# A change to a kernel

A Trainium2 kernel in raw Bass. Each change is traced through the code before it is run; then its result is given, and at the end why.

## The inputs

From the reference program:

~~~python
kernel_name = 'mk_macaron_d2_jaxref_r4_e5dcd2'
~~~

The reference program's inputs, by name, type and shape:

~~~text
L0_attn_x: float32 [4, 1024, 256]
L0_attn_Wq: float32 [256, 256]
L0_attn_Wk: float32 [256, 256]
L0_attn_Wv: float32 [256, 256]
L0_ffn_w_gate: float32 [16, 256]
L0_ffn_w1_e: float32 [16, 128, 256]
L0_ffn_w3_e: float32 [16, 128, 256]
L0_ffn_w2_e: float32 [16, 256, 128]
L0_ffn_w1_s: float32 [256, 256]
L0_ffn_w3_s: float32 [256, 256]
L0_ffn_w2_s: float32 [256, 256]
L1_attn_Wq: float32 [256, 256]
L1_attn_Wk: float32 [256, 256]
L1_attn_Wv: float32 [256, 256]
L1_attn_Wo: float32 [256, 256]
L1_attn_rel: float32 [16, 129]
L1_attn_ln_gamma: float32 [256]
L1_attn_ln_beta: float32 [256]
L1_ffn_weight: float32 [256, 256]
L1_ffn_bias: float32 [256]
~~~

## The kernel

This version passes the check below. Parts that the changes do not touch are left out, as marked.

~~~python
import numpy as np
import concourse.bass as bass
from concourse import mybir
from contextlib import ExitStack
F32 = mybir.dt.float32
F32R = mybir.dt.float32r
BF16 = mybir.dt.bfloat16
U32 = mybir.dt.uint32
ALU = mybir.AluOpType
ACT = mybir.ActivationFunctionType
AXIS = mybir.AxisListType
P = 128
BATCH, SEQ, D = 4, 1024, 256
KD = D // P
BT = SEQ // P
NT = BATCH * BT
CT = 4
CH = CT * P
NCH = NT // CT
E, F = 16, 128
NG, EG = 4, 4
TOP_G, TOP_E = 2, 4
NX = E + 2
HEADS, DH, REL = 16, 16, 128
HG = 4
NHG = HEADS // HG
HP = HG - 1
MQ = 32
BLK, FP6_MAX = 32, 7.5
LN_EPS = 1e-5
BANK = 512
MASKED = -1e30
LOWEST = -3e38
SLOTS = [(0, 0), (0, 1), (0, 2), (1, 0), (1, 1), (2, 0)]
RUNS = [(0, 3), (3, 2), (5, 1)]
KS_ROWS = DH * len(SLOTS)
MROWS = 3
RL = 3 * P
ROUND_EVEN = 1.5 * 2.0 ** 20
ROUND_ODD = ROUND_EVEN + 0.125
class Sem:
    def __init__(self, handle):
        self.handle, self.value = handle, 0
    def on(self, instruction, by=1):
        self.value += by
        instruction.then_inc(self.handle, by)
        return self, self.value
    def dma(self, instruction):
        return self.on(instruction, 16)
class Waiter:
    def __init__(self, engine):
        self.engine, self.seen = engine, {}
    def wait(self, *marks):
        for sem, value in marks:
            if self.seen.get(sem, 0) < value:
                self.engine.wait_ge(sem.handle, value)
                self.seen[sem] = value
class Bank:
    def __init__(self, ap):
        self.ap, self.free = ap, []
def macaron(nc, x_d, wg_d, w1_d, w3_d, w2_d, aq_d, ak_d, av_d, fw_d, fb_d, lq_d, lk_d, lv_d, lo_d,
# ... lines 62 to 64 left out
    def sb(stack, name, shape, dt=F32):
        uid[0] += 1
        return stack.enter_context(nc.sbuf_tensor(f"{name}_{uid[0]}", shape, dt))
    sems = {}
    def S(name):
        if name not in sems:
            sems[name] = Sem(ctx.enter_context(nc.semaphore(name)))
        return sems[name]
    pe_i, act_i, dve_i, pool_i, sp_i = nc.tensor, nc.scalar, nc.vector, nc.gpsimd, nc.sync
    PE, ACTE, DVE, POOL, SP = (Waiter(e) for e in (pe_i, act_i, dve_i, pool_i, sp_i))
    with ctx:
        psum = ctx.enter_context(nc.psum_tensor("psum", [P, 8, BANK], F32))
        def fence():
            s = S("fence")
            for e in (pe_i, act_i, dve_i, pool_i, sp_i):
                mark = s.on(e.drain())
            for w in (PE, ACTE, DVE, POOL, SP):
                w.wait(mark)
        X = sb(ctx, "x", [P, NT, D])
        ident = sb(ctx, "ident", [P, P])
        identb = sb(ctx, "identb", [P, P], BF16)
        def load_x(b):
            return S(f"x_in{b}").dma(sp_i.dma_start(X[:, b * BT:(b + 1) * BT, :],
                                                    x_d[b].rearrange("(t p) d -> p t d", p=P)))
        x_in = [load_x(0)]
        z = S("const").on(pool_i.memset(ident[:, :], 0.0))
        POOL.wait(z)
        z = S("const").on(pool_i.affine_select(out=ident[:, :], in_=ident[:, :], compare_op=ALU.not_equal,
                                               fill=1.0, base=0, pattern=[[-1, P]], channel_multiplier=1))
        POOL.wait(z)
        ident_ok = S("const").on(pool_i.tensor_copy(identb[:, :], ident[:, :]))
        PE.wait(ident_ok)
        def split(stack, name, shape):
            return sb(stack, name + "_hi", shape, F32R), sb(stack, name + "_lo", shape, F32R)
        def split_weight(stage, hi, lo, loaded, by_dve=False):
            ACTE.wait(loaded)
            m = S("w_hi").on(act_i.activation(hi, stage, ACT.Copy))
            if by_dve:
                DVE.wait(m, loaded)
                return S("w_lo_dve").on(dve_i.tensor_tensor(lo, stage, hi.bitcast(F32), ALU.subtract))
            POOL.wait(m, loaded)
            return S("w_lo").on(pool_i.tensor_tensor(lo, stage, hi.bitcast(F32), ALU.subtract))
        def three(out, a, b, first, last, ai, bi):
            (ah, al), (bh, bl) = a, b
            pe_i.matmul(out, ai(ah), bi(bh), start=first, stop=False)
            pe_i.matmul(out, ai(ah), bi(bl), start=False, stop=False)
            return pe_i.matmul(out, ai(al), bi(bh), start=False, stop=last)
        class Moments:
            def __init__(self, stack):
                self.stats = sb(stack, "stats", [P, CT, 6])
                self.mv = sb(stack, "mean_var", [P, NT, 2])
                self.ve, self.sd, self.r, self.t, self.rstd, self.rstd2, self.minus_mean = (
                    sb(stack, name, [P, NT]) for name in (
                        "var_eps", "std", "recip", "newton", "rstd", "rstd2", "minus_mean"))
                self.collected = []
            def collect(self, t0, n, after):
                DVE.wait(*after, *self.collected)
                for t in range(n):
                    m = S("ln").on(dve_i.bn_stats(self.stats[:, t, :], X[:, t0 + t, :]))
                DVE.wait(m)
                for t in range(n):
                    m = S("ln").on(dve_i.bn_aggr(self.mv[:, t0 + t, :], self.stats[:, t, :]))
                self.collected = [m]
            def roots(self, t0, n):
                at = slice(t0, t0 + n)
                DVE.wait(*self.collected)
                S("ln").on(dve_i.tensor_scalar(self.minus_mean[:, at], self.mv[:, at, 0], -1.0, None, ALU.mult))
                m = S("ln").on(dve_i.tensor_scalar(self.ve[:, at], self.mv[:, at, 1], LN_EPS, None, ALU.add))
                yield from self.rsqrt(at, self.rstd, m)
            def second_roots(self):
                at = slice(0, NT)
                DVE.wait(self.ok)
                m = S("ln").on(dve_i.tensor_tensor(self.ve[:, :], self.mv[:, :, 1], self.rstd[:, :], ALU.mult))
                DVE.wait(m)
                m = S("ln").on(dve_i.tensor_tensor(self.ve[:, :], self.ve[:, :], self.rstd[:, :], ALU.mult))
                DVE.wait(m)
                m = S("ln").on(dve_i.tensor_scalar(self.ve[:, :], self.ve[:, :], LN_EPS, None, ALU.add))
                yield from self.rsqrt(at, self.rstd2, m)
            def rsqrt(self, at, out, m):
                def dv(ins):
                    m = S("ln").on(ins)
                    DVE.wait(m)
                    return m
# ... lines 148 to 158 left out
            def norm(self, c, dst, free):
                DVE.wait(self.ok, *free)
                for t in range(CT):
                    tt = c * CT + t
                    m = S("ln").on(dve_i.tensor_scalar(dst[:, t, :], X[:, tt, :], self.mv[:, tt, 0:1],
                                                       self.rstd[:, tt:tt + 1], ALU.subtract, ALU.mult))
                return m
        moments = Moments(ctx)
        def turn(src, dst, bank_of, ready, free):
# ... lines 168 to 181 left out
            turn.done = m
            turn.read = S("turned"), S("turned").value
        def run(gen):
            for _ in gen:
                pass
        def routing_tables(stack):
            pick = sb(stack, "pick", [3 * E, E, P], BF16)
            lower = sb(stack, "lower", [P, E, E])
            glower = sb(stack, "glower", [P, NG, NG])
            z = S("zero_dve").on(dve_i.memset(pick[:, :, :], 0.0))
            POOL.wait(z)
            for part in range(3):
                z = S("zero_pool").on(pool_i.affine_select(
                    out=pick[:, :, :], in_=pick[:, :, :], compare_op=ALU.not_equal, fill=1.0,
                    base=-part * E, pattern=[[-1, E], [0, P]], channel_multiplier=1))
                POOL.wait(z)
            z = S("zero_dve").on(dve_i.memset(lower[:, :, :], 1.0))
            z2 = S("zero_dve").on(dve_i.memset(glower[:, :, :], 1.0))
            POOL.wait(z, z2)
            z = S("zero_pool").on(pool_i.affine_select(
                out=lower[:, :, :], in_=lower[:, :, :], compare_op=ALU.is_gt, fill=0.0,
                base=0, pattern=[[1, E], [-1, E]], channel_multiplier=0))
            z = S("zero_pool").on(pool_i.affine_select(
                out=glower[:, :, :], in_=glower[:, :, :], compare_op=ALU.is_gt, fill=0.0,
                base=0, pattern=[[1, NG], [-1, NG]], channel_multiplier=0))
            return pick, lower, glower, z
        def moe(ready, fresh, tables):
            pick, lower, glower, const_ok = tables
            with ExitStack() as st:
# ... lines 211 to 213 left out
                def next_bank():
                    at[0] += 1
                    return banks[(at[0] - 1) % 6]
# ... lines 217 to 251 left out
                def load_gate():
                    m = S("wg_in").dma(sp_i.dma_start(gate_stage[:, :, :], wg_d))
                    ACTE.wait(wg_zero)
                    POOL.wait(wg_zero)
                    w_ready["g"] = split_weight(gate_stage[:, :, :], wg[0][:, :, 0:E], wg[1][:, :, 0:E], m)
                def load(src, dst, key):
# ... lines 258 to 270 left out
                for half in wg:
                    z = S("zero_pool").on(pool_i.memset(half[:, :, :].bitcast(F32), 0.0))
                wg_zero = z
                def load_pair(e):
                    cols = slice(e * F, (e + 2) * F)
                    load(w1_d[:, :, cols], [w[:, :, cols] for w in w1], ("1", e // 2))
                    load(w3_d[:, :, cols], [w[:, :, cols] for w in w3], ("3", e // 2))
                    load(w2_d[:, e:e + 2, :], [w[:, e:e + 2, :] for w in w2], ("2", e // 2))
# ... lines 279 to 282 left out
                def dv(ins):
                    m = S("route").on(ins)
                    DVE.wait(m)
                    return m
                def ranks(out, val, low, n, ge_, gt_):
                    mine = val.unsqueeze(3).to_broadcast([P, CT, n, n])
                    other = val.unsqueeze(2).to_broadcast([P, CT, n, n])
                    dve_i.tensor_tensor(ge_, other, mine, ALU.is_ge).then_inc(S("route").handle, 1)
                    S("route").value += 1
                    dv(dve_i.tensor_tensor(gt_, other, mine, ALU.is_gt))
                    dv(dve_i.tensor_tensor(ge_, ge_, low.unsqueeze(1).to_broadcast([P, CT, n, n]), ALU.mult))
                    dv(dve_i.tensor_tensor(ge_, ge_, gt_, ALU.max))
                    return dv(dve_i.tensor_reduce(out, ge_, AXIS.X, ALU.add))
# ... lines 296 to 375 left out
                ORDER = list(range(E, NX)) + list(range(E))
# ... lines 377 to 395 left out
                def up(n):
# ... lines 397 to 418 left out
                    hi = S("h_hi").on(act_i.activation(hs[j][0][:, :], h[j][:, :], ACT.Copy))
                    POOL.wait(hi, *hs_free[j])
                    lo = S("h_lo").on(pool_i.tensor_tensor(hs[j][1][:, :], h[j][:, :],
                                                           hs[j][0][:, :].bitcast(F32), ALU.subtract))
                    h_free[j] = [lo]
# ... lines 424 to 445 left out
                def finish(c):
                    PE.wait(done_of[c])
                    for t2 in range(CT // 2):
# ... lines 449 to 459 left out
                        bank.free = [m]
                    ot_free[:] = [(S("back"), S("back").value)]
                    finished[c] = m
                if not fresh:
                    run(moments.roots(0, NT))
                first = prepare(0)
                for _ in range(3 if fresh else 1):
                    next(first)
                load_gate()
                load_pair(ORDER[0])
# ... lines 470 to 472 left out
                while xt_ok[0] is None:
                    next(first)
                prep = first
                for n in range(NCH * NX):
# ... lines 477 to 488 left out
                    up(n)
                    next(prep, None)
                    if n - 1 in pending:
                        down(n - 1)
# ... lines 493 to 496 left out
                    if place < 3:
                        next(prep, None)
                down(NCH * NX - 1)
                finish(NCH - 1)
# ... lines 501 to 503 left out
        def attention_wide(ready):
            with ExitStack() as st:
# ... lines 506 to 511 left out
                def split_weights():
                    for stage, dst, m in zip(stages, (wq, wk, wv), w_in):
                        w_ok[len(w_ok)] = split_weight(stage[:, :, :], dst[0][:, :, :], dst[1][:, :, :], m)
                        yield
# ... lines 516 to 533 left out
                def next_single():
                    at[0] += 1
                    return singles[(at[0] - 1) % 8]
                def project(b, bank_of):
                    par = b % 2
                    for c in range(SEQ // CH):
                        ch = slice(c * CH, (c + 1) * CH)
                        normed = moments.norm(b * BT // CT + c, xn, list(ready[b]) + xn_free)
                        yield
                        yield from turn(xn, xt, bank_of, normed, xt_free)
                        xn_free[:] = [turn.read]
                        turned = turn.done
                        if b == 0 and c == 0:
                            run(split_weights())
                        PE.wait(turned, *w_ok.values())
                        for w, dst, scale in ((wq, qt[par], D ** -0.5), (wk, kt[par], 1.0)):
                            for o in range(KD):
                                bank = bank_of()
                                PE.wait(*bank.free)
                                for k in range(KD):
                                    ins = three(bank.ap, w, xt, k == 0, k == KD - 1,
                                                lambda a: a[:, k, o * P:(o + 1) * P], lambda a: a[:, k, :])
                                m = S("proj").on(ins)
                                ACTE.wait(m, *proj_free[par])
                                hi = S("p_hi").on(act_i.activation(dst[0][:, o, ch], bank.ap, ACT.Copy, scale=scale))
                                DVE.wait(hi)
                                m = S("p_lo").on(dve_i.scalar_tensor_tensor(
                                    out=dst[1][:, o, ch], in0=bank.ap, scalar=scale,
                                    in1=dst[0][:, o, ch].bitcast(F32), op0=ALU.mult, op1=ALU.subtract))
                                bank.free = [m]
                                yield
                        for t2 in range(CT // 2):
                            bank = bank_of()
                            PE.wait(*bank.free)
                            for t in range(2):
                                tt = 2 * t2 + t
                                for k in range(KD):
                                    ins = three(bank.ap[:, t * D:(t + 1) * D], xt, wv, k == 0, k == KD - 1,
                                                lambda a: a[:, k, tt * P:(tt + 1) * P], lambda a: a[:, k, :])
                            m = S("proj").on(ins)
                            xt_free[:] = [m]
                            ACTE.wait(m, *proj_free[par])
                            dst = [a[:, c * CT + 2 * t2:c * CT + 2 * t2 + 2, :].rearrange("p t d -> p (t d)")
                                   for a in v[par]]
                            hi = S("p_hi").on(act_i.activation(dst[0], bank.ap, ACT.Copy))
                            DVE.wait(hi)
                            m = S("p_lo").on(dve_i.tensor_tensor(dst[1], bank.ap, dst[0].bitcast(F32), ALU.subtract))
                            bank.free = [m]
                            yield
                    qkv_ok[b] = m
# ... lines 584 to 645 left out
                def beside():
                    next(proj, None)
                scores(0, beside)
                for n in range(NT):
# ... lines 650 to 658 left out
                    if i == 0:
                        if b:
                            proj_free[(b + 1) % 2] = [(S("pv"), S("pv").value)]
                        proj = project(b + 1, lambda: proj_bank) if b + 1 < BATCH else iter(())
                        beside()
# ... lines 664 to 668 left out
        class Quantize:
            def __init__(self, stack, n):
                self.n, self.nb = n, n * D // BLK
                self.amax, self.scale, self.inv = (sb(stack, s, [P, self.nb]) for s in ("amax", "scale", "inv"))
                self.v, self.e, self.a, self.b, self.shift = (sb(stack, s, [P, self.nb, BLK]) for s in (
                    "scaled", "power", "even", "odd", "shift"))
                self.out = self.v
            def go(self, src, after, factor=None, free=()):
# ... lines 677 to 680 left out
                def dv(ins):
                    m = S("quant").on(ins)
                    DVE.wait(m)
                    return m
# ... lines 685 to 704 left out
                m = S("shift").on(act_i.activation(shift, e, ACT.Copy, scale=ROUND_ODD))
                POOL.wait(m, scaled)
                m = S("odd").on(pool_i.tensor_tensor(b, shift, v, ALU.add))
                POOL.wait(m)
                odd = S("odd").on(pool_i.tensor_tensor(b, b, shift, ALU.subtract))
                DVE.wait(power)
                m = S("quant").on(dve_i.scalar_tensor_tensor(out=a, in0=e, scalar=ROUND_EVEN, in1=v,
# ... lines 712 to 721 left out
                yield
                POOL.wait(m)
                self.done = S("odd").on(pool_i.tensor_tensor(self.out[:, :, :], a, wide(self.scale), ALU.mult))
                yield
                yield
        def take_turns(gens, width, apart, beside):
            waiting, active, rounds = list(gens), [], apart
            while waiting or active:
                if waiting and len(active) < width and rounds >= apart:
                    active.append(waiting.pop(0))
                    rounds = 0
                rounds += 1
                active = [g for g in active if next(g, True) is None]
                next(beside, None)
            run(beside)
        def fp6_linear(ready, final, beside=None):
            with ExitStack() as st:
                TILES = 2
                WIDTH = 6
                banks = [Bank(psum[:, i, :]) for i in range(8)]
                at = [0]
                def next_bank():
                    at[0] += 1
                    return banks[(at[0] - 1) % 8]
# ... lines 746 to 755 left out
                bias_in = S("w_in1").dma(sp_i.dma_start(bias[:, :], fb_d.unsqueeze(0)))
                PE.wait(bias_in, S("zero_pool").on(pool_i.memset(ones[:, :], 1.0)))
                wt_ok = []
                def weights():
# ... lines 760 to 839 left out
        class HeadTables:
            def __init__(self, stack):
                self.wo = sb(stack, "wo", [P, KD, D])
                self.qkv = [split(stack, n, [P, KD, D]) for n in ("wq", "wk", "wv")]
                self.gb = sb(stack, "gamma_beta", [P, 2, KD])
                self.band = sb(stack, "band", [P, 3, NHG, HP, 2 * P], BF16)
                self.band_dve = sb(stack, "band_dve", [P, NHG, 2 * P])
                self.band_q = sb(stack, "band_q", [P, HEADS, 2 * P], BF16)
                self.rel_scr = nc.dram_tensor("rel_scr", (HEADS, RL), F32, kind="Internal").ap()
                self.ok = []
            def fill(self, stack, next_bank):
# ... lines 851 to 856 left out
                flat = lambda a: a[:, :, :].rearrange("p h n -> p (h n)")
                m = S("line0").on(pool_i.memset(line[:, :], MASKED))
                POOL.wait(m)
                z = S("line0").on(pool_i.memset(line[:, P + REL:RL], 0.0))
                SP.wait(z)
                m = S("rel_in").dma(sp_i.dma_start(line[:, P - 1:P + REL], rel_d))
                wo_in = S("wo_in").dma(sp_i.dma_start(self.wo[:, :, :], lo_d.rearrange("(k p) o -> p k o", p=P)))
                with nc.allow_non_contiguous_dma("1 KB of gamma and beta"):
                    for i, src in enumerate((gamma_d, beta_d)):
                        gb_in = S("gb_in").dma(sp_i.dma_start(self.gb[:, i, :], src.rearrange("(k p) -> p k", p=P)))
                POOL.wait(m)
                m = S("line0").on(pool_i.tensor_copy(far[:, :], line[:, P - 1 + REL:P + REL]))
                POOL.wait(m)
                m = S("line0").on(pool_i.tensor_scalar(line[:, P - 1:P + REL], line[:, P - 1:P + REL], far[:, 0:1],
                                                       None, ALU.subtract))
                SP.wait(m)
                rel_out = S("rel_out").dma(sp_i.dma_start(self.rel_scr, line[:, :]))
                z = S("line0").on(pool_i.memset(flip[:, :], 0.0))
                POOL.wait(z)
                flip_ok = S("line0").on(pool_i.affine_select(
                    out=flip[:, :], in_=flip[:, :], compare_op=ALU.not_equal, fill=1.0, base=-(P - 1),
                    pattern=[[1, P]], channel_multiplier=1))
# ... lines 879 to 891 left out
                def fetch(h2):
                    i = (h2 // 2 + 1) % 2
                    SP.wait(*stage_free[i])
                    view = stage[i][:, :].rearrange("p (h q) -> p h q", h=2)
                    ins_of[h2] = i, S(f"stage_in{i}").dma(sp_i.dma_start(
                        view, bass.AP(self.rel_scr.tensor, h2 * RL, [[1, P], [RL, 2], [1, 2 * P]])))
                fetch(0)
                for h2 in range(0, HEADS, 2):
# ... lines 900 to 923 left out
                    for part in range(3):
# ... lines 925 to 927 left out
                        if part < 2:
                            POOL.wait(m)
                            m = S("band_rest").on(pool_i.tensor_tensor(left[:, 0:n, :], now[:, 0:n, :], at,
                                                                       ALU.subtract))
                            now = left
# ... lines 933 to 940 left out
        def attention_heads(ready, tables):
            with ExitStack() as st:
                qk_scr = nc.dram_tensor("qk_scr", (2, 2, 3, D, SEQ), BF16, kind="Internal").ap()
                m_scr = nc.dram_tensor("m_scr", (2, 3, HG * BT, P), BF16, kind="Internal").ap()
# ... lines 945 to 948 left out
                NR = 3
                qs = [sb(st, f"qs{i}", [KS_ROWS + MROWS, HG, SEQ], BF16) for i in range(NR)]
                ks = [sb(st, f"ks{i}", [KS_ROWS + MROWS, HG, SEQ], BF16) for i in range(NR)]
                v1 = [sb(st, f"v1{i}", [P, BT, HEADS, DH + 1]) for i in range(2)]
                NPT = 3 * HG
# ... lines 954 to 959 left out
                NJ = 1
# ... lines 961 to 974 left out
                def next_st():
                    at["st"] += 1
                    return st_banks[(at["st"] - 1) % 3]
                def next_mx():
                    at["mx"] += 1
                    return mx_banks[(at["mx"] - 1) % 3]
# ... lines 981 to 983 left out
                def project(b, rests):
                    par = b % 2
                    for c in range(SEQ // CH):
# ... lines 987 to 990 left out
                        yield
                        POOL.wait(normed)
                        added = S("y0").on(pool_i.tensor_tensor(xc, xc, xn[:, :, :], ALU.add))
                        x_added[b] = added
                        yield
# ... lines 996 to 1001 left out
                        for k in range(KD):
# ... lines 1003 to 1017 left out
                            bank.free = [full]
                            POOL.wait(full, *xt_free)
                            lo = S("xt_lo").on(pool_i.tensor_tensor(xt[1][:, k, :], rest[:, :],
                                                                    xt[0][:, k, :].bitcast(F32), ALU.subtract))
                            rest_free[:] = [lo]
                            yield
                        PE.wait(lo)
                        for n, (w, scale) in enumerate(((wq, DH ** -0.5), (wk, 1.0))):
                            for o in range(KD):
# ... lines 1027 to 1042 left out
                                m = S("part").on(act_i.activation(parts[:, 1, o, :], rest[:, :], ACT.Copy))
                                POOL.wait(m, *parts_free[o])
                                m = S("part2").on(pool_i.tensor_tensor(parts[:, 2, o, :], rest[:, :],
                                                                       parts[:, 1, o, :], ALU.subtract))
                                rest_free[:] = [m]
# ... lines 1048 to 1072 left out
                x_added = {}
                qs_free = [[] for _ in range(NR)]
                loaded = {}
                def load(u):
                    b, g = divmod(u, NHG)
                    par, r = b % 2, u % NR
                    SP.wait(*(scr_ok[b, n, o] for n in range(2) for o in range(KD)), *qs_free[r])
                    for s0, count in RUNS:
                        for n, dst in enumerate((qs[r], ks[r])):
                            part = SLOTS[s0][n]
                            step = SLOTS[s0 + 1][n] - part if count > 1 else 0
# ... lines 1084 to 1092 left out
                def maxima(u):
                    r, i2 = u % NR, u % 2
                    g = u % NHG
                    POOL.wait(*m3_free[i2])
                    z = S("m3z").on(pool_i.memset(m3[i2][:, :, :], LOWEST))
                    DVE.wait(z)
                    PE.wait(loaded[u])
                    for h in range(HG):
                        for i in (x for pair in zip(range(BT - 1, -1, -1), range(BT // 2)) for x in pair):
                            col = h * BT + i
                            w = (i + 1) * P
                            bw = min(w, 2 * P)
                            far = w - bw
                            cut = min(far, BANK) if w > BANK else 0
                            lhs = qs[r][0:KS_ROWS, h, i * P:(i + 1) * P]
                            if cut:
                                bank = next_mx()
                                PE.wait(*bank.free)
                                m = S("smax").on(pe_i.matmul(bank.ap[:, 0:cut], lhs, ks[r][0:KS_ROWS, h, 0:cut],
                                                             start=True, stop=True))
                                DVE.wait(m)
                                m = S("rmax").on(dve_i.tensor_reduce(m3[i2][:, col, 0:1], bank.ap[:, 0:cut],
                                                                     AXIS.X, ALU.max))
                                bank.free = [m]
                            bank = next_mx()
                            PE.wait(*bank.free)
                            n = w - cut
                            m = S("smax").on(pe_i.matmul(bank.ap[:, 0:n], lhs, ks[r][0:KS_ROWS, h, cut:w],
                                                         start=True, stop=True))
                            DVE.wait(m)
                            if far > cut:
                                S("rmax").on(dve_i.tensor_reduce(m3[i2][:, col, 1:2], bank.ap[:, 0:far - cut],
                                                                 AXIS.X, ALU.max))
                            DVE.wait(*junk_free[col % NJ])
                            m = S("rmax").on(dve_i.tensor_tensor_reduce(
                                junk[col % NJ][:, 0:bw], bank.ap[:, far - cut:n], band_q[:, g * HG + h, 2 * P - bw:2 * P],
                                1.0, LOWEST, ALU.add, ALU.max, m3[i2][:, col, 2:3]))
                            junk_free[col % NJ] = [m]
                            bank.free = [m]
                            yield
                    DVE.wait(m)
                    m = S("mm").on(dve_i.tensor_reduce(mm[i2][:, :], m3[i2][:, :, :], AXIS.X, ALU.max, negate=True))
                    m3_free[i2] = [m]
                    yield
                    bank = next_mx()
                    PE.wait(m, *bank.free)
                    m = S("smax").on(pe_i.transpose(bank.ap[0:HG * BT, 0:P], mm[i2][:, :], ident[:, :]))
                    DVE.wait(m)
                    m = S("mm").on(dve_i.tensor_copy(mt[:, :], bank.ap[0:HG * BT, 0:P]))
                    bank.free = [m]
                    DVE.wait(m, *mparts_free)
                    for i in range(3):
                        m = S("mm").on(dve_i.tensor_copy(mparts[:, i, :], mt[:, :]))
                        yield
                        DVE.wait(m)
                        if i < 2:
                            m = S("mm").on(dve_i.tensor_tensor(mt[:, :], mt[:, :], mparts[:, i, :], ALU.subtract))
                            yield
                            DVE.wait(m)
                    SP.wait(m)
                    m = S("m_out").dma(sp_i.dma_start(m_scr[i2].rearrange("i c p -> c i p"), mparts[:, :, :]))
                    mparts_free[:] = [m]
                    SP.wait(m)
                    m_ok[u] = S(f"m_in{i2}").dma(sp_i.dma_start(
                        qs[r][KS_ROWS:KS_ROWS + MROWS, :, :].rearrange("i h s -> i (h s)"),
                        m_scr[i2].rearrange("i c p -> i (c p)")))
                    yield
                ys_free, yt_free, yd_free, rden_free = [[], []], [], [], []
                finished = {}
                CELLS = [(0, 0), (0, 1), (1, 0), (4, 1), (1, 1), (2, 0), (5, 1), (2, 1), (3, 0), (6, 1), (3, 1),
                         (7, 1)]
                HALF = BANK // P
                assert sorted(CELLS) == [(j, c) for j in range(BT) for c in range(SEQ // BANK) if j < (c + 1) * HALF]
                FIRST, LAST = [{c: next(j for j, h in cells if h == c) for c in range(SEQ // BANK)}
                               for cells in (CELLS, CELLS[::-1])]
                due = []
                def run_due():
                    job, *args = due.pop(0)
                    job(*args)
                def attend(u):
                    b, g = divmod(u, NHG)
                    r, par = u % NR, b % 2
                    PE.wait(m_ok[u], v1_ok[b])
                    def values(j, c, slots, marks):
                        q0 = max(j * P, c * BANK)
                        PE.wait(*marks)
                        if j == FIRST[c]:
                            PE.wait(*y_banks[c].free)
                        for h in range(HG):
                            ins = pe_i.matmul(y_banks[c].ap[h * MQ:h * MQ + DH + 1, q0 - c * BANK:BANK],
                                              v1[par][:, j, g * HG + h, :], pt[slots[h]][:, 0:(c + 1) * BANK - q0],
                                              start=(j == FIRST[c]), stop=(j == LAST[c]))
                        m = S("yv").on(ins)
                        for slot in slots.values():
                            pt_free[slot] = [m]
                        if j == LAST[c]:
                            ACTE.wait(m, *ys_free[c])
                            ys_ok[u, c] = S("ys").on(act_i.activation(ys[:, c * BANK:(c + 1) * BANK],
                                                                      y_banks[c].ap, ACT.Copy))
                            y_banks[c].free = [ys_ok[u, c]]
                        v1_free[par] = [m]
                    for j, c in CELLS:
                        q0, q1 = max(j * P, c * BANK), (c + 1) * BANK
                        n = q1 - q0
                        b1 = min(q1, (j + 2) * P)
                        slots, marks = {}, []
                        for h in (HG - 1, *range(HG - 1)):
                            bank = next_st()
                            PE.wait(*bank.free)
                            near = b1 > q0
                            by_pe = near and h < HP
                            ins = pe_i.matmul(bank.ap[:, 0:n], ks[r][:, h, j * P:(j + 1) * P], qs[r][:, h, q0:q1],
                                              start=True, stop=not by_pe)
                            for i in range(3 if by_pe else 0):
                                ins = pe_i.matmul(bank.ap[:, 0:b1 - q0], identb[:, :],
                                                  band[:, i, g, h, q0 - j * P:b1 - j * P],
                                                  start=False, stop=(i == 2))
                            m = S("st").on(ins)
                            if near and not by_pe:
                                DVE.wait(m)
                                m = S("biased").on(dve_i.tensor_tensor(
                                    bank.ap[:, 0:b1 - q0], bank.ap[:, 0:b1 - q0],
                                    band_dve[:, g, q0 - j * P:b1 - j * P], ALU.add))
                            slot = at["pt"] % NPT
                            at["pt"] += 1
                            ACTE.wait(m, *pt_free[slot])
                            m = S("pexp").on(act_i.activation(pt[slot][:, 0:n], bank.ap[:, 0:n], ACT.Exp))
                            bank.free = [m]
                            slots[h] = slot
                            marks.append(m)
                            yield
                        due.append((values, j, c, slots, marks))
                        if len(due) > 2:
                            run_due()
                    qs_free[r] = [(S("st"), S("st").value)]
                ys_ok = {}
                def conclude(u):
                    b, g = divmod(u, NHG)
                    while not all((u, c) in ys_ok for c in range(SEQ // BANK)):
                        yield
                    yield
                    for t4 in range(BT // CT):
                        bank = next_mx()
                        PE.wait(ys_ok[u, t4], *bank.free)
                        for t in range(CT):
                            tt = t4 * CT + t
                            ins = pe_i.transpose(bank.ap[:, t * P:(t + 1) * P], ys[:, tt * P:(tt + 1) * P],
                                                 ident[:, :])
                        m = S("yturn").on(ins)
                        ys_free[t4] = [m]
                        view = bank.ap.rearrange("p (t h n) -> p t h n", t=CT, h=HG)
                        DVE.wait(m, *rden_free)
                        m = S("rden").on(dve_i.reciprocal(rden[:, :, :], view[:, :, :, DH]))
                        DVE.wait(m, *yt_free)
                        m = S("ydiv").on(dve_i.tensor_tensor(
                            yt[:, t4 * CT:(t4 + 1) * CT, g * HG * DH:(g + 1) * HG * DH].rearrange(
                                "p t (h d) -> p t h d", d=DH),
                            view[:, :, :, 0:DH], rden[:, :, :].unsqueeze(3).to_broadcast([P, CT, HG, DH]), ALU.mult))
                        bank.free = [m]
                        rden_free[:] = [m]
                        yield
                    if g < NHG - 1:
                        return
                    yield
                    DVE.wait(x_added[b])
                    for t4 in range(BT // CT):
                        for k in range(KD):
                            bank = next_mx()
                            PE.wait(m, *bank.free)
                            for t in range(CT):
                                ins = pe_i.transpose(bank.ap[:, t * P:(t + 1) * P],
                                                     yt[:, t4 * CT + t, k * P:(k + 1) * P], ident[:, :])
                            turned = S("yturn").on(ins)
                            ACTE.wait(turned, *yd_free)
                            copied = S("yd").on(act_i.activation(yd[:, k, :], bank.ap, ACT.Copy))
                            bank.free = [copied]
                            yield
                        for t2 in range(CT // 2):
                            bank = next_mx()
                            PE.wait(copied, *bank.free)
                            for t in range(2):
                                tt = 2 * t2 + t
                                for k in range(KD):
                                    ins = pe_i.matmul(bank.ap[:, t * D:(t + 1) * D], yd[:, k, tt * P:(tt + 1) * P],
                                                      wo[:, k, :], start=(k == 0), stop=(k == KD - 1))
                            product = S("wo").on(ins)
                            yd_free[:] = [product]
                            DVE.wait(product)
                            t0 = b * BT + t4 * CT + 2 * t2
                            dst = X[:, t0:t0 + 2, :].rearrange("p t d -> p (t d)")
                            added = S("heads_x").on(dve_i.tensor_tensor(dst, bank.ap, dst, ALU.add))
                            bank.free = [added]
                            yield
                            moments.collect(t0, 2, [added])
                    yt_free[:] = [turned]
                    m = added
                    finished[b] = m
                NU = BATCH * NHG
                run(moments.roots(0, NT))
                run(moments.second_roots())
                ACTE.wait(moments.ok)
                run(project(0, [(rest, []), (pt[0], pt_free[0])]))
                for y in y_banks:
                    y.free = [S("zero_dve").on(dve_i.memset(y.ap, 0.0))]
                for i in range(NR):
                    z = S("zero_dve").on(dve_i.memset(ks[i][KS_ROWS:KS_ROWS + MROWS, :, :], 1.0))
                for i in range(2):
                    z = S("zero_dve").on(dve_i.memset(v1[i][:, :, :, DH:DH + 1], 1.0))
                PE.wait(z)
                for u in range(min(NR, NHG)):
                    load(u)
                ATTEND_STEPS = HG * len(CELLS)
                MAXIMA_STEPS = HG * BT + 7
                MAXIMA_LEAD = 1.5
                stream = (x for u in range(NU) for x in maxima(u))
                taken = 0
                proj, tail = iter(()), iter(())
                for u in range(NU):
                    b, g = divmod(u, NHG)
                    if g == 0:
                        proj = project(b + 1, [(rest, [])]) if b + 1 < BATCH else iter(())
                    while m_ok.get(u) is None:
                        next(stream)
                        taken += 1
                    for step, _ in enumerate(attend(u)):
                        if taken < (u + MAXIMA_LEAD + step / ATTEND_STEPS) * MAXIMA_STEPS:
                            next(stream, None)
                            taken += 1
                        next(tail, None)
                        if step % 3 == 0:
                            next(proj, None)
                    if g == 1:
                        run(proj)
                    if u + NR < NU:
                        load(u + NR)
                    run(tail)
                    tail = conclude(u)
                while due:
                    run_due()
                run(tail)
                fence()
                return [[finished[b]] for b in range(BATCH)]
        ready = [[m] for m in x_in]
        with ExitStack() as st:
            tables = routing_tables(st)
            ready = moe(ready, True, tables)
            ready = attention_wide(ready)
            ready = moe(ready, False, tables)
        with ExitStack() as st:
            tables = HeadTables(st)
            ready = fp6_linear(ready, final=False, beside=tables.fill)
            ready = attention_heads(ready, tables)
        fp6_linear(ready, final=True)
def kernel(**inputs):
    import concourse.bacc as bacc
    from concourse.bass_utils import run_bass_kernel_spmd
    a = {k: np.asarray(v) for k, v in inputs.items()}
    def turned(w):
        return np.ascontiguousarray(w.T)
    def by_group(w):
        return np.ascontiguousarray(w.reshape(D, NHG, HG, DH).transpose(0, 1, 3, 2).reshape(D, D))
    def up(we, ws):
        w = np.concatenate([we.reshape(E * F, D), ws], 0)
        return np.ascontiguousarray(w.T.reshape(KD, P, NX * F).transpose(1, 0, 2))
    w2s = a["L0_ffn_w2_s"].reshape(D, NX - E, F).transpose(2, 1, 0)
    w2 = np.concatenate([a["L0_ffn_w2_e"].transpose(2, 0, 1), w2s], 1)
    arrays = {
        "x": a["L0_attn_x"],
        "wg": np.ascontiguousarray(a["L0_ffn_w_gate"].T.reshape(KD, P, E).transpose(1, 0, 2)),
        "w1": up(a["L0_ffn_w1_e"], a["L0_ffn_w1_s"]),
        "w3": up(a["L0_ffn_w3_e"], a["L0_ffn_w3_s"]),
        "w2": np.ascontiguousarray(w2),
        "aq": turned(a["L0_attn_Wq"]), "ak": turned(a["L0_attn_Wk"]), "av": turned(a["L0_attn_Wv"]),
        "fw": a["L1_ffn_weight"], "fb": a["L1_ffn_bias"],
        "lq": by_group(turned(a["L1_attn_Wq"])), "lk": by_group(turned(a["L1_attn_Wk"])), "lv": turned(a["L1_attn_Wv"]),
        "lo": turned(a["L1_attn_Wo"]),
        "rel": a["L1_attn_rel"], "gamma": a["L1_attn_ln_gamma"], "beta": a["L1_attn_ln_beta"],
    }
    nc = bacc.Bacc("TRN2", target_bir_lowering=False, num_devices=1)
    ins = [nc.dram_tensor(n + "_dram", v.shape, mybir.dt.from_np(v.dtype), kind="ExternalInput").ap()
           for n, v in arrays.items()]
    out = nc.dram_tensor("out_dram", (BATCH, SEQ, D), F32, kind="ExternalOutput").ap()
    macaron(nc, *ins, out)
    r = run_bass_kernel_spmd(nc, [{n + "_dram": v for n, v in arrays.items()}], core_ids=[0])
    return r.results[0]["out_dram"]
~~~

## The check

Each version is built for the chip and then run in the instruction-level simulator with its race detector on. The run must end, and the outputs must be finite and agree with the reference within bounds. A version can fail by a data race, a semaphore race, a deadlock, NaN or inf, wrong values, a read of memory that it has not written, or a refusal by the build. The simulator fills memory that was never written with NaN and refuses most reads of bytes that still belong to an earlier tile.

## Change 1, to the kernel above

~~~diff
--- before.py
+++ after.py
@@ -1294,8 +1294,6 @@
                 run(project(0, [(rest, []), (pt[0], pt_free[0])]))
                 for y in y_banks:
                     y.free = [S("zero_dve").on(dve_i.memset(y.ap, 0.0))]
-                for i in range(NR):
-                    z = S("zero_dve").on(dve_i.memset(ks[i][KS_ROWS:KS_ROWS + MROWS, :, :], 1.0))
                 for i in range(2):
                     z = S("zero_dve").on(dve_i.memset(v1[i][:, :, :, DH:DH + 1], 1.0))
                 PE.wait(z)
@@ -1305,7 +1303,14 @@
                 MAXIMA_STEPS = HG * BT + 7
                 MAXIMA_LEAD = 1.5
                 stream = (x for u in range(NU) for x in maxima(u))
-                taken = 0
+                next(stream)
+                taken = 1
+                z = S("m3z"), S("m3z").value
+                for i in range(NR):
+                    POOL.wait(z)
+                    z = S("zero_pool").on(pool_i.memset(ks[i][KS_ROWS:KS_ROWS + MROWS, :, :], 1.0))
+                POOL.wait(z)
+                ones_ok = z
                 proj, tail = iter(()), iter(())
                 for u in range(NU):
                     b, g = divmod(u, NHG)
@@ -1314,6 +1319,7 @@
                     while m_ok.get(u) is None:
                         next(stream)
                         taken += 1
+                    PE.wait(ones_ok)
                     for step, _ in enumerate(attend(u)):
                         if taken < (u + MAXIMA_LEAD + step / ATTEND_STEPS) * MAXIMA_STEPS:
                             next(stream, None)
~~~

### Trace

1. The hunks in order.
   - Hunk 1 removes three DVE memsets of `ks[i][96:99, :, :]` to 1.0, each of which incremented `zero_dve`.
   - Hunk 2 replaces `taken = 0` with one `next(stream)` and `taken = 1`. It takes z as the `m3z` mark, then puts three Pool memsets on the same `ks` rows, incrementing `zero_pool`, with a `POOL.wait(z)` before each and one after. The last mark is named `ones_ok`.
   - Hunk 3 adds `PE.wait(ones_ok)` before each `attend(u)` loop.

2. What went with the removed block? The old `PE.wait(z)` used the final `zero_dve` mark, which covered the y memsets, the ks memsets and the v1 memsets. Now z is rebound by the `v1` loop, whose second memset is still the last increment. All `zero_dve` increments here sit on DVE, so the mark is a DVE completion count. It still covers y and v1, and ks needs a new cover.

3. Who reads rows 96 to 98 of `ks`? `KS_ROWS` = 16*6 = 96 and `MROWS` = 3. In `maxima` both operands are `ks[r][0:KS_ROWS, ...]` and `qs[r][0:KS_ROWS, ...]`, so rows 96 to 98 are not touched. In `attend` the stationary operand is `ks[r][:, h, j * P:(j + 1) * P]`, all 99 rows. `conclude` reads neither tensor, and the deferred `values` jobs read v1 and pt. The first read is therefore attend(0)'s first matmul.

4. Does the early `next(stream)` reach an unwritten row? It runs maxima(0): m3z memset, `DVE.wait(z)`, `PE.wait(loaded[0])`, then column i = 7. There w = 1024, bw = 256, far = 768 and cut = 512, giving two matmuls on rows 0:96. `loaded[0]` exists, because `load(u)` for u = 0, 1, 2 is issued earlier. The generator then yields. No 99-row read occurs.

5. Can Pool stall? After that step `S("m3z").value` is 1, incremented by Pool's own memset of `m3[0]`. `POOL.wait(z)` asks for 1. Memset i = 0 gives zero_pool V+1; i = 1 waits V+1 and gives V+2; i = 2 waits V+2 and gives V+3; the final wait asks for V+3. Pool waits only for its own earlier instructions, so no cycle forms. Later maxima(1) work on Pool queues behind these.

6. Semaphore race on `zero_pool`? Every printed increment of it is on a Pool instruction, and the three new ones are separated by waits. PE's wait for V+3 can be met only after all three memsets. The Trainium skill (GPSIMD Engine Reference) says a mark gates on all eight cores finishing, with writes landed in SBUF, so PE sees the ones. The wait sits before `enumerate(attend(u))` is advanced, and PE executes it before attend(0)'s matmuls. For u = 1 to 15 the `seen` table drops it, harmlessly, as the rows are never rewritten.

7. Do the Pool memsets collide with the loads, now possibly in flight? `load` fills slots through `RUNS` (0,3), (3,2), (5,1), that is 6 slots of 16 rows, rows 0 to 95. Its DMA lines are left out; nothing printed assigns it rows 96 to 98. The `m_in` DMA writes `qs` rows 96:99, a different tensor. Maxima matmuls read ks rows 0:96 at the same time as the memset, on other partitions. The byte sets are disjoint.

8. Could the ks bytes still have an older user? The memsets come after project(0) and after loads into the same tensors. The end of `fp6_linear`, which frees the earlier memory, is left out, so its ordering cannot be confirmed here. The change moves the write later, though onto another engine.

9. Is the operand legal? Pool memset into SBUF bf16, start partition 96, 3 partitions, 4*1024 elements each. There is no PSUM operand; the y memsets stay on DVE. Space does not change.

10. Does the step accounting shift? `MAXIMA_STEPS` = 4*8+7 = 39. The while loop for u = 0 continues until `m_ok[0]` is set, now from taken = 1. The generator yields 32 columns, one after mm, five in the parts loop and one at the end: 39. taken is 39 on exit either way. Attend then compares against (0+1.5)*39 = 58.5 as before, and the last unit uses `next(stream, None)`. `proj` is still assigned before its first use. PE order over maxima and attend is unchanged.

11. Nothing found fails. The riskiest new access is the Pool write of ks rows 96:99 against attend's 99-row read, closed by `PE.wait(ones_ok)`. What remains is the unseen load lines and the exit of fp6_linear. The forecast is a pass.

Verdict before the run: it passes the check (chance of passing: 92 in 100).

### Result

The version passed the check.

## Why change 1 passed

A near version failed with a data race:

~~~text
RaceCondition: Serialization hazard (Pool instruction with Q7 core 0 writing SBUF partitions 96-111 then Pool instruction with Q7 core 6 writing SBUF partitions 96-111): the earlier instruction is Pool instruction #441 and engine Pool is only synchronized with Pool instructions through #440 when the current instruction issues; two Q7 cores both reading, or both writing, the same 16 SBUF partitions at the same time can corrupt data and hang the Pool engine (seen on trn2 hardware). Make the Pool engine wait for the earlier instruction's completion before it issues the current one.
Earlier instruction:
[cut]
~~~

From that version to this one:

~~~diff
--- before.py
+++ after.py
@@ -1310,4 +1310,5 @@
                     POOL.wait(z)
                     z = S("zero_pool").on(pool_i.memset(ks[i][KS_ROWS:KS_ROWS + MROWS, :, :], 1.0))
+                POOL.wait(z)
                 ones_ok = z
                 proj, tail = iter(()), iter(())
~~~

The edit moves three memsets from DVE to Pool, and their operand `ks[i][KS_ROWS:KS_ROWS + MROWS, :, :]` starts at partition 96. Counted from that start, Q7 core 0 writes partitions 96 to 98. In an operand that starts at partition 0 and spans 128, core 6 serves 96 to 111. The message states the rule: two Q7 cores must not write the same 16 partitions at once, so Pool must wait for the earlier instruction.

Both borders need a wait. On entry, the `m3z` memset covers `m3` and is followed by `POOL.wait(z)` with z its mark. Inside the loop each memset waits for the one before, although both use core 0. On exit, the last `POOL.wait(z)` holds Pool until the third memset is complete.

The near version lacks only that last line. Its message names Pool #441 with core 0, synchronised only through #440. That fits #441 as the third `ks` memset and #440 as the second, whose mark the last trip awaited. The later instruction is not named; likely it is the `m3` memset of the next `maxima` or a Pool operation of `project`. `PE.wait(ones_ok)` orders PE only and does nothing for this pair. In the kernel before the change these rows were written by DVE, so no Q7 core was involved.

On a chip. No chip run of this version is shown, and a pass in the simulator leaves that open.

The trace in hindsight. The forecast was right, but the closing reasons covered only part of the risk. Step 6 correctly orders the ones before attend's 99-row read through `PE.wait(ones_ok)`. Steps 5 and 9 list the Pool waits and the start partition 96, yet treat the waits only as a stall question and never ask which Q7 core writes those rows. The real exposure, core 0 against core 6 across neighbouring Pool instructions, was therefore left unexamined. Step 11 names the PE read as the riskiest access and misses the Pool neighbours.

The counts 39, 58.5, cut 512 and V+3 recompute correctly.

Steps 7 and 8 leaned on left-out load lines and the exit of `fp6_linear`; the pass settles both for the simulator only.

To carry over. When a memset of a few rows that start off partition 0 moves to Pool, count the Q7 cores from its start partition and check for a completion wait both before it and after it, against Pool neighbours that reach those partitions with another core. A wait on the consuming engine does not supply either.
